# A change to a kernel

A Trainium2 kernel in Tile for eight cores. Each change is traced through the code before it is run; then its result is given, and at the end why.

## The inputs

From the reference program:

~~~python
kernel_name = 'mk_xattn_ffn_d1_seqx_r4_693b3c'
~~~

The reference program's inputs, by name, type and shape, before any split over the cores:

~~~text
x: bfloat16 [8, 512, 256]
ctx_1024: bfloat16 [8, 512, 256]
L0_xattn_Wq: bfloat16 [256, 256]
L0_xattn_Wkv: bfloat16 [256, 512]
L0_xattn_Wout: bfloat16 [256, 256]
L0_xattn_bout: bfloat16 [256]
L0_ffn_q_node_w: bfloat16 [15, 256]
L0_ffn_q_node_b: bfloat16 [15]
L0_ffn_q_w1: bfloat16 [16, 256, 64]
L0_ffn_q_b1: bfloat16 [16, 64]
L0_ffn_q_w2: bfloat16 [16, 64, 256]
L0_ffn_q_b2: bfloat16 [16, 256]
L0_ffn_k_node_w: bfloat16 [15, 256]
L0_ffn_k_node_b: bfloat16 [15]
L0_ffn_k_w1: bfloat16 [16, 256, 64]
L0_ffn_k_b1: bfloat16 [16, 64]
L0_ffn_k_w2: bfloat16 [16, 64, 256]
L0_ffn_k_b2: bfloat16 [16, 256]
L0_ffn_v_node_w: bfloat16 [15, 256]
L0_ffn_v_node_b: bfloat16 [15]
L0_ffn_v_w1: bfloat16 [16, 256, 64]
L0_ffn_v_b1: bfloat16 [16, 64]
L0_ffn_v_w2: bfloat16 [16, 64, 256]
L0_ffn_v_b2: bfloat16 [16, 256]
~~~

## The kernel

This version passes the check below.

~~~python
import numpy as np
import ml_dtypes
from contextlib import ExitStack
from concourse import mybir
import concourse.bass as bass
from concourse.libnrt import CoreAddress
from concourse.replica_groups import get_dma_mask_from_physical, logical_to_physical_core_id
F32 = mybir.dt.float32
BF = mybir.dt.bfloat16
FP = mybir.dt.float16
I32 = mybir.dt.int32
A = mybir.ActivationFunctionType
O = mybir.AluOpType
AX = mybir.AxisListType
PSUM = bass.MemoryType.PSUM
SHIFT = 8.0
DEN_MIN = 2.0 ** -8
DEN_MAX = 60000.0
BIG = float(2.0 ** 100)
TREES = ("q", "k", "v")
ORDER = (1, 0, 2)
def input_shard_spec():
    m = ("core_a", "core_b", "hbm")
    return {"x": (m, None, None), "ctx_1024": (m, None, None)}
def _tree_tables():
    mask = np.zeros((48, 3, 8, 128), np.float32)
    sel = np.zeros((48, 48), np.float32)
    for leaf in range(16):
        cur, col = 0, np.zeros(16, np.float32)
        for lev in range(4):
            bit = (leaf >> (3 - lev)) & 1
            col[cur] = 1.0 if bit else -1.0
            col[15] -= 1.0 if bit else 0.0
            cur = 2 * cur + 1 + bit
        for t in range(3):
            c, half = leaf // 2, leaf % 2
            mask[t * 16:t * 16 + 16, t, c, half * 64:half * 64 + 64] = BIG * col[:, None]
            col3 = col.copy()
            col3[15] += 1.0
            sel[t * 16:t * 16 + 16, t * 16 + leaf] = col3
    return mask.reshape(48, -1), sel
def kernel(tc, ins, outs):
    nc = tc.nc
    bf = ml_dtypes.bfloat16
    mask_np, sel_np = _tree_tables()
    idn = np.zeros((128, 129), np.float32)
    idn[:, 0:128] = np.eye(128)
    idn[:, 128] = -1.0 * (np.arange(128) // 16 % 2 == 1)
    mask_d = nc.inline_tensor(mask_np.astype(bf), name="masktab")
    sel_d = nc.inline_tensor(sel_np.astype(bf), name="seltab")
    idn_d = nc.inline_tensor(idn, name="idn")
    idb_d = nc.inline_tensor(np.eye(128, dtype=bf), name="idb")
    idf_d = nc.inline_tensor(np.eye(128, dtype=np.float16), name="idf")
    with ExitStack() as es:
        es.enter_context(tc.manual_schedule())
        W = es.enter_context(tc.tile_pool(name="w", bufs=1))
        D = es.enter_context(tc.tile_pool(name="d", bufs=1))
        T = es.enter_context(tc.tile_pool(name="t", bufs=2))
        PP = es.enter_context(tc.tile_pool(name="pp", bufs=4))
        psO = es.enter_context(tc.tile_pool(name="psO", bufs=1, space=PSUM))
        psM = es.enter_context(tc.tile_pool(name="psM", bufs=3, space=PSUM))
        psSx = ExitStack()
        psS = psSx.enter_context(tc.tile_pool(name="psS", bufs=1, space=PSUM))
        x = D.tile([128, 4, 256], BF, name="x")
        ctx = D.tile([128, 4, 256], BF, name="ctx")
        idb = W.tile([128, 128], BF, name="idb")
        idf = W.tile([128, 128], FP, name="idf")
        ident = W.tile([128, 129], F32, name="ident")
        wq = W.tile([128, 2, 256], BF, name="wq")
        wkv = W.tile([128, 2, 512], BF, name="wkv")
        wo = W.tile([128, 2, 256], BF, name="wo")
        bo = W.tile([128, 256], BF, name="bo")
        nwt = W.tile([48, 256], BF, name="nwt")
        nb = W.tile([48, 1], BF, name="nb")
        b1r = W.tile([24, 128], BF, name="b1r")
        b2 = W.tile([128, 3, 256], BF, name="b2")
        w1s = W.tile([128, 3, 16, 2, 64], BF, name="w1s")
        w1 = W.tile([128, 3, 2, 16, 64], BF, name="w1")
        w2 = W.tile([128, 3, 8, 256], BF, name="w2")
        mask = W.tile([128, 3, 8, 128], BF, name="mask")
        selw = W.tile([128, 48], BF, name="selw")
        wqd = W.tile([128, 2, 16, 2, 16], BF, name="wqd")
        wkd = W.tile([128, 2, 16, 2, 16], BF, name="wkd")
        V = D.tile([128, 8, 16, 17], FP, name="V")
        gT = D.tile([128, 4, 128], FP, name="gT")
        selT = D.tile([128, 4, 128], FP, name="selT")
        warm = W.tile([128, 512], BF, name="warm")
        epsc = W.tile([128, 1], F32, name="epsc")
        onec = W.tile([128, 1], F32, name="onec")
        mhalf = W.tile([128, 4], F32, name="mhalf")
        nc.gpsimd.memset(warm[:], 0.0)
        nc.gpsimd.memset(nwt[:], 0.0)
        nc.gpsimd.memset(nb[:], 1.0)
        xr = ins["x"][0].rearrange("(t p) d -> p t d", p=128)
        nc.sync.dma_start(out=x[:, 0], in_=xr[:, 0])
        nc.scalar.dma_start(out=idb[:], in_=idb_d[:, :])
        nc.sync.dma_start(out=ctx[:], in_=ins["ctx_1024"][0].rearrange("(t p) d -> p t d", p=128))
        nc.scalar.dma_start(out=ident[:], in_=idn_d[:, :])
        nc.sync.dma_start(out=wkv[:], in_=ins["L0_xattn_Wkv"][:, :].rearrange("(p k) n -> p k n", k=2))
        nc.sync.dma_start(out=wq[:], in_=ins["L0_xattn_Wq"][:, :].rearrange("(p k) n -> p k n", k=2))
        nc.sync.dma_start(out=x[:, 1:4], in_=xr[:, 1:4])
        nc.sync.dma_start(out=wo[:], in_=ins["L0_xattn_Wout"][:, :].rearrange("(p k) n -> p k n", k=2))
        nc.sync.dma_start(out=bo[:], in_=ins["L0_xattn_bout"][:].rearrange("(a n) -> a n", a=1).to_broadcast([128, 256]))
        nc.vector.memset(epsc[:], 1e-5)
        nc.vector.memset(mhalf[:], -0.5)
        nc.vector.memset(onec[:], 1.0)
        nc.scalar.preload_act_table_set("natural_log_exp_and_others")
        nc.gpsimd.memset(V[:, :, :, 16:17], 1.0)
        nc.gpsimd.memset(b2[:].bitcast(I32), 0.0)
        nc.gpsimd.memset(selw[:].bitcast(I32), 0.0)
        nc.vector.memset(gT[:].bitcast(I32), 0.0)
        nc.vector.memset(selT[:].bitcast(I32), 0.0)
        nc.gpsimd.memset(mask[:].bitcast(I32), 0.0)
        for t, n in enumerate(TREES):
            nc.sync.dma_start(out=nwt[t * 16:t * 16 + 15, :], in_=ins[f"L0_ffn_{n}_node_w"][:, :])
            nc.sync.dma_start(out=b1r[t * 8:t * 8 + 8, :], in_=ins[f"L0_ffn_{n}_b1"][:, :].rearrange("(c l) h -> c (l h)", l=2))
            with nc.allow_non_contiguous_dma(reason="small bias vectors"):
                nc.sync.dma_start(out=nb[t * 16:t * 16 + 15, :], in_=ins[f"L0_ffn_{n}_node_b"][:].rearrange("(n a) -> n a", a=1))
            nc.sync.dma_start(out=b2[t * 16:t * 16 + 16, t, :], in_=ins[f"L0_ffn_{n}_b2"][:, :])
        nc.sync.dma_start(out=selw[0:48, :], in_=sel_d[:, :])
        nc.sync.dma_start(out=mask[0:48], in_=mask_d[:, :].rearrange("p (t c j) -> p t c j", t=3, c=8))
        for t in ORDER:
            n = TREES[t]
            nc.sync.dma_start(out=w1s[:, t], in_=ins[f"L0_ffn_{n}_w1"][:, :, :].rearrange("l (p k) h -> p l k h", k=2))
            nc.sync.dma_start(out=w2[:, t], in_=ins[f"L0_ffn_{n}_w2"][:, :, :].rearrange("(c l) h o -> (l h) c o", l=2))
        nc.sync.dma_start(out=idf[:], in_=idf_d[:, :])
        pw = psO.tile([128, 512], F32, name="po")
        def keep_warm(n, cols=512):
            for _ in range(n):
                nc.tensor.matmul(pw[:, 0:cols], warm[:, 0:128], warm[:, 0:cols], start=True, stop=True)
        keep_warm(7)
        xnT = D.tile([128, 2, 512], FP, name="xnT")
        xnL = D.tile([128, 2, 512], FP, name="xnL")
        ctxT = D.tile([128, 2, 512], BF, name="ctxT")
        qx = D.tile([128, 4, 512], FP, name="qx")
        kT = D.tile([128, 4, 1024], FP, name="kT")
        nwT = W.tile([128, 2, 48], BF, name="nwT")
        st = D.tile([128, 4, 6], F32, name="st")
        mv = D.tile([128, 4, 2], F32, name="mv")
        lv = D.tile([128, 4], F32, name="lv")
        rs = D.tile([128, 4], F32, name="rs")
        xf = D.tile([128, 4, 256], F32, name="xf")
        xb = D.tile([128, 4, 256], F32, name="xb")
        b1f = W.tile([128, 24], F32, name="b1f")
        nbneg = W.tile([48, 1], F32, name="nbneg")
        wk4 = wkv[:, :, 0:256].rearrange("p k (h d) -> p k h d", h=16)
        wq4 = wq[:].rearrange("p k (h d) -> p k h d", h=16)
        wkg = [[wkd[:, k, 4 * g:4 * g + 4].rearrange("p h u d -> p (h u d)") for k in range(2)] for g in range(4)]
        wqg = [[wqd[:, k, 4 * g:4 * g + 4].rearrange("p h u d -> p (h u d)") for k in range(2)] for g in range(4)]
        def x_stats(t):
            nc.vector.bn_stats(st[:, t, :], x[:, t, :])
        def x_norm(ts):
            for t in ts:
                nc.vector.bn_aggr(mv[:, t, :], st[:, t, :])
            c = slice(ts[0], ts[-1] + 1)
            if ts[0] > 0:
                nc.gpsimd.tensor_scalar(lv[:, c], mv[:, c, 1], 1e-5, 0.0, op0=O.add, op1=O.add)
                nc.gpsimd.tensor_tensor(rs[:, c], lv[:, c], mhalf[:, 0:len(ts)], op=O.pow)
                return
            nc.scalar.activation(lv[:, c], mv[:, c, 1], A.Ln, bias=epsc[:])
            nc.scalar.activation(rs[:, c], lv[:, c], A.Exp, scale=-0.5)
        def x_scale(ts):
            for t in ts:
                nc.vector.tensor_scalar(xf[:, t, :], x[:, t, :], mv[:, t, 0:1], rs[:, t:t + 1], op0=O.subtract, op1=O.mult)
        def copy(eng, out, in_):
            if eng == "act":
                nc.scalar.copy(out, in_)
            else:
                nc.vector.tensor_copy(out, in_)
        def ctx_t(t):
            pt = psM.tile([128, 2, 128], BF, name="pm")
            for k in range(2):
                nc.tensor.transpose(pt[:, k, :], ctx[:, t, k::2], idb[:])
            nc.scalar.copy(ctxT[:, :, t * 128:t * 128 + 128], pt[:])
        def ctx_k(g, eng):
            pk = psM.tile([128, 512], F32, name="pm")
            for k in range(2):
                nc.tensor.matmul(pk[:], wkg[g][k], ctxT[:, k, :], start=(k == 0), stop=(k == 1))
            copy(eng, kT[:, g, 0:512], pk[:])
        def proj_v(kbs, eng):
            ps = psM.tile([128, len(kbs), 256], F32, name="pm")
            for i, kb in enumerate(kbs):
                src = ctxT if kb < 4 else xnT
                c0 = (kb % 4) * 128
                for k in range(2):
                    nc.tensor.matmul(ps[:, i], src[:, k, c0:c0 + 128], wkv[:, k, 256:512], start=(k == 0), stop=(k == 1))
            copy(eng, V[:, kbs[0]:kbs[-1] + 1, :, 0:16], ps[:].rearrange("p k (h d) -> p k h d", h=16))
        def x_t(t, eng):
            c = slice(t * 128, t * 128 + 128)
            pt = psM.tile([128, 2, 128], F32, name="pm")
            for k in range(2):
                nc.tensor.transpose(pt[:, k, :], xf[:, t, k::2], ident[:, 0:128])
            copy(eng, xnT[:, :, c], pt[:])
            nc.vector.tensor_tensor(xnL[:, :, c], pt[:], xnT[:, :, c], op=O.subtract)
        def proj_q(t, g0, ng, eng):
            c = slice(t * 128, t * 128 + 128)
            ps = psM.tile([128, ng, 128], F32, name="pm")
            for g in range(ng):
                for i, (k, src) in enumerate(((0, xnT), (1, xnT), (0, xnL), (1, xnL))):
                    nc.tensor.matmul(ps[:, g, :], wqg[g0 + g][k], src[:, k, c], start=(i == 0), stop=(i == 3))
            qh = T.tile([128, ng, 128], FP, name="qh")
            copy(eng, qh[:], ps[:])
            nc.vector.scalar_tensor_tensor(qx[:, g0:g0 + ng, c], qh[:], ident[:, 128:129], ps[:], op0=O.mult, op1=O.add)
        def proj_k(t, eng):
            c = slice(t * 128, t * 128 + 128)
            pk = psM.tile([128, 4, 128], F32, name="pm")
            for g in range(4):
                for k in range(2):
                    nc.tensor.matmul(pk[:, g, :], wkg[g][k], xnT[:, k, c], start=(k == 0), stop=(k == 1))
            copy(eng, kT[:, :, 512 + t * 128:640 + t * 128], pk[:])
        def small_weights():
            ptn = psM.tile([128, 2, 48], BF, name="pm")
            for k in range(2):
                nc.tensor.transpose(ptn[:, k, :], nwt[:, k::2], idb[0:48, 0:48])
            nc.vector.tensor_copy(nwT[:], ptn[:])
            ptb = psM.tile([128, 24], BF, name="pm")
            nc.tensor.transpose(ptb[:], b1r[:], idb[0:24, 0:24])
            nc.vector.tensor_copy(b1f[:], ptb[:])
            nc.vector.tensor_scalar(nbneg[:], nb[:], -1.0, None, op0=O.mult)
        x_stats(0)
        x_norm([0])
        x_scale([0])
        for u in range(2):
            for k in range(2):
                nc.vector.tensor_copy(wkd[:, k, :, u, :], wk4[:, k])
        for u in range(2):
            for k in range(2):
                nc.vector.tensor_copy(wqd[:, k, :, u, :], wq4[:, k])
        for t in range(4):
            ctx_t(t)
            if t == 1:
                x_t(0, "act")
        keep_warm(2)
        ctx_k(0, "act")
        keep_warm(1)
        x_stats(1)
        x_stats(2)
        proj_q(0, 0, 2, "act")
        x_stats(3)
        proj_q(0, 2, 2, "act")
        x_norm([1, 2, 3])
        x1 = D.tile([128, 4, 256], F32, name="x1")
        q2T = D.tile([128, 2, 512], FP, name="q2T")
        k2T = D.tile([128, 2, 512], FP, name="k2T")
        v2 = D.tile([128, 4, 256], FP, name="v2")
        every = [D.tile([128, 8, 256], BF, name=f"every{t}") for t in range(4)]
        for t in range(4):
            nc.gpsimd.tensor_add(xb[:, t], x[:, t], bo[:])
        for e in every:
            nc.gpsimd.memset(e[:].bitcast(I32), 0.0)
        class Fill:
            pass
        def s_fill(t, units):
            f = Fill()
            f.units = units
            s = psS.tile([128, 4, 4, 128], F32, name="s")
            for u, (g, kb) in enumerate(units):
                for j in range(4):
                    r = 32 * j
                    nc.tensor.matmul(s[:, j, u, :], kT[r:r + 32, g, kb * 128:kb * 128 + 128],
                                     qx[r:r + 32, g, t * 128:t * 128 + 128], start=True, stop=True,
                                     skip_group_check=True)
            f.P = PP.tile([128, 4, 4, 128], FP, name="P")
            nc.scalar.activation(f.P[:], s[:], A.Exp, bias=-SHIFT, scale=0.25)
            if units[0][1] == 4 + t:
                for j in range(4):
                    nc.gpsimd.affine_select(f.P[:, j], f.P[:, j], pattern=[[0, 4], [1, 128]],
                                            compare_op=O.is_ge, fill=0.0, base=0, channel_multiplier=-1)
            return f
        def av(po, f, first):
            for u, (g, kb) in enumerate(f.units):
                for j in range(4):
                    h = 4 * g + j
                    nc.tensor.matmul(po[:, h, :], f.P[:, j, u, :], V[:, kb, h, :], start=(first and u + j == 0), stop=True,
                                     skip_group_check=True)
        stream = []
        for t in range(4):
            if t == 0:
                fills = [[(g, kb) for kb in range(4)] for g in range(4)]
                fills.insert(2, [(g, 4) for g in range(4)])
            else:
                fills = [[(g, kb) for g in range(4)] for kb in range(4 + t)]
                fills.insert(len(fills) - 2, [(g, 4 + t) for g in range(4)])
            for i, units in enumerate(fills):
                stream.append((t, units, i == len(fills) - 3, i == len(fills) - 1))
        tail = [0]
        xTall = D.tile([128, 4, 2, 2, 128], FP, name="xTall")
        dens = D.tile([128, 4, 16], F32, name="dens")
        flag = W.tile([1, 1], I32, name="flag")
        cnt = W.tile([128, 1], F32, name="cnt")
        cnts = W.tile([1, 8, 16], F32, name="cnts")
        mine = W.tile([1, 16], F32, name="mine")
        nc.gpsimd.memset(mine[:], 0.0)
        nc.gpsimd.memset(cnts[:], 0.0)
        def guard():
            ok = W.tile([128, 64], F32, name="ok")
            df = dens[:].rearrange("p t h -> p (t h)")
            nc.vector.tensor_scalar(ok[:], df, DEN_MIN, None, op0=O.is_ge)
            nc.vector.scalar_tensor_tensor(ok[:], df, DEN_MAX, ok[:], op0=O.is_le, op1=O.mult)
            nc.vector.tensor_reduce(cnt[:], ok[:], axis=AX.X, op=O.add)
        def guard_flag():
            pc = psM.tile([1, 1], F32, name="pm")
            nc.tensor.matmul(pc[:], cnt[:], onec[:], start=True, stop=True)
            nc.vector.tensor_copy(mine[0:1, 0:1], pc[:])
        def chain(t, po, check=True):
            yield 0.0, 0.84, 0.0
            rd = T.tile([128, 16], F32, name="rd")
            nc.vector.tensor_scalar(dens[:, t], po[:, :, 16], DEN_MIN / 2, None, op0=O.max)
            nc.vector.reciprocal(rd[:], dens[:, t])
            o = T.tile([128, 16, 16], F32, name="o")
            nc.vector.tensor_tensor(o[:], po[:, :, 0:16], rd[:].unsqueeze(2).to_broadcast([128, 16, 16]), op=O.mult)
            yield 0.43, 0.8, 0.0
            pt = psM.tile([128, 2, 128], F32, name="pm")
            of = o[:].rearrange("p h d -> p (h d)")
            for k in range(2):
                nc.tensor.transpose(pt[:, k, :], of[:, k::2], ident[:, 0:128])
            oT = T.tile([128, 2, 2, 128], FP, name="oT")
            nc.vector.tensor_copy(oT[:, 0], pt[:])
            nc.vector.tensor_tensor(oT[:, 1], pt[:], oT[:, 0], op=O.subtract)
            yield 0.43, 1.2, 0.68
            ps = psM.tile([128, 256], F32, name="pm")
            for i in range(2):
                for k in range(2):
                    nc.tensor.matmul(ps[:], oT[:, i, k, :], wo[:, k, :], start=(i + k == 0), stop=(i + k == 2))
            nc.vector.tensor_tensor(x1[:, t, :], ps[:], xb[:, t, :], op=O.add)
            st2 = T.tile([128, 6], F32, name="st2")
            mv2 = T.tile([128, 2], F32, name="mv2")
            rs2 = T.tile([128, 1], F32, name="rs2")
            nc.vector.bn_stats(st2[:], x1[:, t, :])
            nc.vector.bn_aggr(mv2[:], st2[:])
            nc.vector.tensor_scalar(rs2[:], mv2[:, 1:2], 1e-5, None, op0=O.add)
            nc.gpsimd.tensor_tensor(rs2[:], rs2[:], mhalf[:, 0:1], op=O.pow)
            yield 0.0, 0.33, 0.0
            xn2 = T.tile([128, 256], F32, name="xn2")
            nc.vector.tensor_scalar(xn2[:], x1[:, t, :], mv2[:, 0:1], rs2[:], op0=O.subtract, op1=O.mult)
            yield 0.43, 0.8, 0.0
            pt = psM.tile([128, 2, 128], F32, name="pm")
            for k in range(2):
                nc.tensor.transpose(pt[:, k, :], xn2[:, k::2], ident[:, 0:128])
            xT = xTall[:, t]
            nc.vector.tensor_copy(xT[:, 0], pt[:])
            nc.vector.tensor_tensor(xT[:, 1], pt[:], xT[:, 0], op=O.subtract)
            yield 0.22, 0.26, 0.0
            ps = psM.tile([48, 128], F32, name="pm")
            for i in range(2):
                for k in range(2):
                    nc.tensor.matmul(ps[:], nwT[:, k, :], xT[:, i, k, :], start=(i + k == 0), stop=(i + k == 2))
            nc.vector.tensor_scalar(gT[0:48, t, :], ps[:], nbneg[:], None, op0=O.is_ge)
            yield 0.06, 0.2, 0.0
            ps = psM.tile([48, 128], F32, name="pm")
            nc.tensor.matmul(ps[:], selw[:], gT[:, t, :], start=True, stop=True)
            nc.vector.tensor_scalar(selT[0:48, t, :], ps[:], 0.0, None, op0=O.max)
            if t == 3 and check:
                guard()
        def ffn(t, order):
            tok = slice(t * 128, t * 128 + 128)
            xT = xTall[:, t]
            hids = {}
            def l1(tr):
                hid = T.tile([128, 8, 128], FP, name="hid", bufs=3)
                hids[tr] = hid
                for g in range(2):
                    for i in range(4):
                        yield 0.165, (0.95 if i == 3 else 0.0), i == 0
                        if i == 0:
                            ph = psM.tile([128, 4, 128], F32, name="pm")
                        c = 4 * g + i
                        nc.tensor.matmul(ph[:, i, :], mask[:, tr, c, :], gT[:, t, :], start=True, stop=False)
                        for k in range(2):
                            nc.tensor.matmul(ph[:, i, :], w1[:, tr, k, 2 * c:2 * c + 2, :].rearrange("p l h -> p (l h)"),
                                             xT[:, 0, k, :], start=False, stop=(k == 1))
                    if tail[0] == 2 or (tail[0] == 1 and g == 1):
                        for i in range(4):
                            c = 4 * g + i
                            nc.scalar.activation(hid[:, c, :], ph[:, i, :], A.Relu, bias=b1f[:, 8 * tr + c:8 * tr + c + 1])
                    else:
                        hb = T.tile([128, 4, 128], FP, name="hb")
                        nc.vector.scalar_tensor_tensor(hb[:], ph[:], -30000.0,
                                                       b1f[:, 8 * tr + 4 * g:8 * tr + 4 * g + 4].unsqueeze(2).to_broadcast([128, 4, 128]),
                                                       op0=O.max, op1=O.add)
                        nc.vector.tensor_scalar(hid[:, 4 * g:4 * g + 4, :], hb[:], 0.0, None, op0=O.max)
            def l2(tr):
                hid = hids[tr]
                for half in range(2):
                    yield 0.48, (0.35 if half else 0.0), half == 0
                    if tr < 2:
                        if half == 0:
                            pq = psM.tile([128, 2, 128], F32, name="pm")
                        nc.tensor.matmul(pq[:, half, :], b2[:, tr, half * 128:half * 128 + 128], selT[:, t, :], start=True, stop=False)
                        for c in range(8):
                            nc.tensor.matmul(pq[:, half, :], w2[:, tr, c, half * 128:half * 128 + 128], hid[:, c, :],
                                             start=False, stop=(c == 7))
                    else:
                        if half == 0:
                            pq = psM.tile([128, 256], F32, name="pm")
                            nc.tensor.matmul(pq[:], selT[:, t, :], b2[:, 2, :], start=True, stop=False)
                        for c in range(4 * half, 4 * half + 4):
                            nc.tensor.matmul(pq[:], hid[:, c, :], w2[:, 2, c, :], start=False, stop=(c == 7))
                if tr < 2:
                    nc.vector.tensor_copy((q2T if tr == 0 else k2T)[:, :, tok], pq[:])
                else:
                    nc.vector.tensor_copy(v2[:, t, :], pq[:])
            a, b, c = order
            yield from l1(a)
            yield from l1(b)
            yield from l2(a)
            if t == 3:
                yield from l2(b)
                yield from l1(c)
            else:
                yield from l1(c)
                yield from l2(b)
            yield from l2(c)
        heavy = []
        chains = []
        class Steps:
            def __init__(self, gen):
                self.gen = gen
                self.cost = next(gen)
            def emit(self):
                self.cost = next(self.gen, None)
            def some(self, n):
                for _ in range(n):
                    self.emit()
        class Clock:
            now = dve = act = exp_end = chain_at = 0.0
            evicted = [0.0] * 3
            def heavy_start(self, step):
                return max(self.now, self.evicted[-3] + 0.06) if step.cost[2] else self.now
            def pick(self, slot):
                for step in heavy:
                    if gate.get(step, 0) <= slot:
                        return step
                return None
            def heavy(self, step):
                pe, dve, alloc = step.cost[0:3]
                self.now = self.heavy_start(step) + pe
                if dve < 0:
                    self.act = max(self.act, self.exp_end, self.now + 0.1) - dve
                    self.evicted.append(self.act)
                elif dve > 0:
                    self.dve = max(self.dve, self.now + 0.1) + dve
                    self.evicted.append(self.dve)
                step.emit()
                if step.cost is None:
                    heavy.remove(step)
            def chain(self):
                step = chains[0]
                pe, dve, post = step.cost
                self.now = max(self.now, self.chain_at if pe else 0.0)
                if pe:
                    self.now = max(self.now, self.evicted[-3] + 0.06) + pe
                self.dve = max(self.dve, self.now + 0.1, self.chain_at) + dve
                if pe:
                    self.evicted.append(self.dve)
                self.chain_at = self.dve + post + 0.08
                step.emit()
                if step.cost is None:
                    chains.pop(0)
        clk, gate = Clock(), {}
        def early0():
            yield 0.43, 0.35, True
            ctx_k(1, "dve")
            yield 0.43, 0.7, True
            proj_k(0, "dve")
            x_scale([1])
            yield 0.43, -0.5, True
            ctx_k(2, "act")
            yield 0.43, 0.35, True
            proj_v([0, 1], "dve")
            yield 0.43, -0.5, True
            proj_v([2, 3], "act")
        def early1():
            yield 0.43, 0.8, True
            x_t(1, "dve")
            yield 0.43, -0.5, True
            ctx_k(3, "act")
        def early2():
            yield 0.22, 0.7, True
            proj_v([4], "dve")
            x_scale([2])
            yield 0.43, 0.83, True
            proj_q(1, 0, 2, "dve")
        def early3():
            yield 0.43, 1.2, True
            proj_q(1, 2, 2, "dve")
            x_scale([3])
        def single(pe, dve, fn, *args):
            yield pe, dve, True
            fn(*args)
        plan = [(0, early0()), (1, early1()), (2, early2()), (3, early3()),
                (4, single(0.43, -0.5, proj_k, 1, "act")), (4, single(0.43, 0.8, x_t, 2, "dve")),
                (5, single(0.22, 0.3, proj_v, [5], "dve")),
                (5, single(0.43, 0.83, proj_q, 2, 0, 2, "dve")), (6, single(0.43, 0.83, proj_q, 2, 2, 2, "dve")),
                (6, single(0.1, 0.3, small_weights)),
                (7, single(0.43, -0.5, proj_k, 2, "act")), (8, single(0.43, 0.8, x_t, 3, "dve")),
                (8, single(0.22, 0.3, proj_v, [6], "dve")),
                (9, single(0.43, 0.83, proj_q, 3, 0, 2, "dve")),
                (9, single(0.43, 0.83, proj_q, 3, 2, 2, "dve")),
                (10, single(0.43, -0.5, proj_k, 3, "act")),
                (10, single(0.22, 0.3, proj_v, [7], "dve"))]
        for slot, gen in plan:
            heavy.append(Steps(gen))
            gate[heavy[-1]] = slot
        held, ready, po = [], [], {}
        def do_av(item):
            t, f, last = item
            first = t not in po
            if first:
                po[t] = psO.tile([128, 16, 17], F32, name="po")
            av(po[t], f, first)
            if last:
                chains.append(Steps(chained(t)))
                clk.chain_at = clk.now
        def chained(t):
            yield from chain(t, po[t])
            heavy.append(Steps(ffn(t, ORDER)))
        for i, (t, units, is_diag, is_last) in enumerate(stream):
            f = s_fill(t, units)
            clk.now = max(clk.now, clk.exp_end + 0.08) + 0.42
            clk.exp_end = max(clk.now + 0.08, clk.act) + 1.76 + (0.3 if i == 0 else 0.0)
            avs = ready
            ready = [(t, f, is_last)]
            if is_diag:
                held, ready = [(t, f, False)], []
            elif is_last:
                avs, held = avs + held, []
            for item in avs:
                had = len(chains)
                do_av(item)
                clk.now += 0.5
                if len(chains) > had == 0:
                    clk.chain()
            if i == 0:
                for _ in range(5):
                    clk.heavy(heavy[0])
            limit = clk.exp_end - 0.02
            while clk.now < limit:
                if chains and (chains[0].cost[0] == 0 or clk.chain_at <= clk.now):
                    if clk.now + chains[0].cost[0] <= limit + 0.1:
                        clk.chain()
                        continue
                step = clk.pick(i)
                if step is not None and clk.heavy_start(step) + step.cost[0] <= limit + 0.1:
                    clk.heavy(step)
                elif chains and clk.chain_at + chains[0].cost[0] <= limit:
                    clk.chain()
                else:
                    n = int((limit - clk.now) / 0.3)
                    if n > 0:
                        pd = psM.tile([128, 512], F32, name="pm")
                        for _ in range(n):
                            nc.tensor.matmul(pd[:], warm[:, 0:128], warm[:], start=True, stop=True)
                    break
            if i in (1, 4, 7):
                tt = ORDER[i // 3]
                nc.gpsimd.tensor_copy(w1[:, tt].bitcast(I32).rearrange("p k l h -> p l k h"), w1s[:, tt].bitcast(I32))
        for item in ready:
            do_av(item)
            clk.now += 0.55
        psSx.close()
        psT = es.enter_context(tc.tile_pool(name="psT", bufs=4, space=PSUM))
        res = [D.tile([128, 256], BF, name=f"res{t}") for t in range(4)]
        mx = [D.tile([128, 2], F32, name=f"mx{t}") for t in range(4)]
        nm = [D.tile([128, 1], F32, name=f"nm{t}") for t in range(4)]
        sm = [D.tile([128, 1], F32, name=f"sm{t}") for t in range(4)]
        rc = [D.tile([128, 1], F32, name=f"rc{t}") for t in range(4)]
        p2 = [D.tile([128, 512], FP, name=f"p2{t}") for t in range(4)]
        pT = [D.tile([128, 4, 128], FP, name=f"pT{t}") for t in range(4)]
        s2, pa = [None] * 4, [None] * 4
        def scores2(t, c0, c1, reduce=True):
            if s2[t] is None:
                s2[t] = psT.tile([128, 512], F32, name="s2")
            for oc in range(2):
                nc.tensor.matmul(s2[t][:, c0:c1], q2T[:, oc, t * 128:t * 128 + 128], k2T[:, oc, c0:c1],
                                 start=(oc == 0), stop=(oc == 1))
            if reduce:
                reduce2(t, c0, c1)
        def reduce2(t, c0, c1):
            i = 0 if c0 == 0 else 1
            nc.vector.tensor_reduce(mx[t][:, i:i + 1], s2[t][:, c0:c1], axis=AX.X, op=O.max)
        def negmax2(t, split=True):
            if split and t < 3:
                nc.vector.tensor_scalar(nm[t][:], mx[t][:, 0:1], mx[t][:, 1:2], -1.0 / 16, op0=O.max, op1=O.mult)
            else:
                nc.vector.tensor_scalar(nm[t][:], mx[t][:, 0:1], -1.0 / 16, None, op0=O.mult)
        def exp2(t):
            nc.scalar.activation(p2[t][:], s2[t][:], A.Exp, bias=nm[t][:], scale=1.0 / 16, accum_out=sm[t][:])
        def finish2(t):
            nc.vector.scalar_tensor_tensor(res[t][:], pa[t][:], rc[t][:], x1[:, t, :], op0=O.mult, op1=O.add)
        def transpose2(t, eng):
            pt = psM.tile([128, 4, 128], FP, name="pm")
            for kb in range(4):
                nc.tensor.transpose(pt[:, kb, :], p2[t][:, kb * 128:kb * 128 + 128], idf[:])
            copy(eng, pT[t][:], pt[:])
        def av2(t, kbs):
            if pa[t] is None:
                pa[t] = psT.tile([128, 256], F32, name="s2")
            for kb in kbs:
                nc.tensor.matmul(pa[t][:], pT[t][:, kb, :], v2[:, kb, :], start=(kb == 0), stop=(kb == 3))
        def scores2_early():
            for t in range(3):
                yield 0.32, 0.47, True
                scores2(t, 0, 384)
        comm = ExitStack()
        heavy.append(Steps(scores2_early()))
        tail[0] = 2
        while chains:
            step = clk.pick(99)
            if chains[0].cost[0] and clk.now < clk.chain_at and step is not None:
                clk.heavy(step)
            else:
                clk.chain()
        last = heavy.pop()
        while heavy:
            clk.heavy(heavy[0])
        tail[0] = 1
        steps = last.some
        cc = comm.enter_context(tc.collective(replica_groups=[list(range(8))],
                                              shared_outs=[cnts[:]] + [e[:] for e in every], sems=5))
        steps(8)
        guard_flag()
        inc = cc.remote_dma_broadcast_einops(cnts[:], mine[:], remote_sem=cc.sems[4], repeat="R p f -> S p R f")
        cc.wait_inc(cc.sems[4], inc, acquire=[cnts[:]])
        steps(8)
        steps(4)
        steps(2)
        for t in range(2):
            scores2(t, 384, 512)
        for t in range(2):
            negmax2(t)
        exp2(0)
        exp2(1)
        steps(6)
        transpose2(0, "dve")
        scores2(2, 384, 512)
        negmax2(2)
        scores2(3, 0, 512)
        negmax2(3)
        transpose2(1, "dve")
        exp2(2)
        exp2(3)
        av2(0, range(3))
        steps(1)
        steps(1)
        av2(1, range(3))
        transpose2(2, "act")
        for t in range(4):
            nc.vector.reciprocal(rc[t][:], sm[t][:])
        av2(0, [3])
        finish2(0)
        av2(1, [3])
        finish2(1)
        transpose2(3, "act")
        av2(2, range(4))
        finish2(2)
        av2(3, range(4))
        finish2(3)
        safe = W.tile([1, 1], F32, name="safe")
        nc.vector.tensor_reduce(safe[:], cnts[:, :, 0], axis=AX.X, op=O.add)
        nc.vector.tensor_scalar(flag[:], safe[:], 8 * 8192 - 0.5, None, op0=O.is_lt)
        def store(t):
            eng = nc.sync if t % 2 == 0 else nc.scalar
            eng.dma_start(out=outs[0][:, t * 128:t * 128 + 128, :].rearrange("r p f -> p r f"), in_=every[t][:])
        for arm in tc.SwitchCoreId([mybir.EngineType.Pool], n=128):
            rank = arm.logical % 8
            chip = [logical_to_physical_core_id(arm.logical - rank + r, arm.node_id_4) for r in range(8)]
            masks = [get_dma_mask_from_physical(c, chip[0]) for c in chip]
            root = CoreAddress.from_physical(chip[0])
            for t in range(4):
                cc.remote_dma(every[t][:, rank, :], res[t][:], remote_sem=cc.sems[t], pid=root.pnc,
                              routing_id=root.rid, dma_engine_mask=masks[rank])
                if rank == 0:
                    cc.wait_inc(cc.sems[t], sum(m.bit_count() for m in masks), acquire=[every[t][:]])
        comm.close()
        for t in range(4):
            store(t)
        unsafe = nc.values_load(flag[0:1, 0:1], min_val=0, max_val=1)
        with tc.If(unsafe != 0, preferred_fallthrough_block=True, label="exact"):
            for t in range(4):
                nkb = 5 + t
                negm = T.tile([128, 128], F32, name="negm")
                nc.vector.memset(negm[:], 0.0)
                for h in range(16):
                    g, r = h // 4, 32 * (h % 4)
                    lq = qx[r:r + 32, g, t * 128:t * 128 + 128]
                    hm = T.tile([128, 3], F32, name="hm")
                    nk = (nkb - 1) * 128
                    parts = [(0, 512)] + ([(512, nk)] if nk > 512 else [])
                    for i, (c0, c1) in enumerate(parts):
                        sq = psT.tile([128, 512], F32, name="s2")
                        nc.tensor.matmul(sq[:, 0:c1 - c0], lq, kT[r:r + 32, g, c0:c1], start=True, stop=True)
                        nc.vector.tensor_reduce(hm[:, i:i + 1], sq[:, 0:c1 - c0], axis=AX.X, op=O.max)
                    sq = psT.tile([128, 128], F32, name="s2")
                    nc.tensor.matmul(sq[:], lq, kT[r:r + 32, g, nk:nk + 128], start=True, stop=True)
                    sd = T.tile([128, 128], F32, name="sd")
                    nc.vector.tensor_copy(sd[:], sq[:])
                    nc.gpsimd.affine_select(sd[:], sd[:], pattern=[[-1, 128]], compare_op=O.is_ge, fill=-3.0e38,
                                            base=0, channel_multiplier=1)
                    n = len(parts)
                    nc.vector.tensor_reduce(hm[:, n:n + 1], sd[:], axis=AX.X, op=O.max)
                    nc.vector.tensor_reduce(negm[:, h:h + 1], hm[:, 0:n + 1], axis=AX.X, op=O.max, negate=True)
                pt = psM.tile([128, 128], F32, name="pm")
                nc.tensor.transpose(pt[:], negm[:], ident[:, 0:128])
                nmT = T.tile([128, 128], F32, name="nmT")
                nc.vector.tensor_copy(nmT[:], pt[:])
                po = psO.tile([128, 16, 17], F32, name="po")
                for h in range(16):
                    g, r = h // 4, 32 * (h % 4)
                    for b0 in range(0, nkb, 4):
                        nb_ = min(4, nkb - b0)
                        sT = psT.tile([128, 4, 128], F32, name="s2")
                        for b in range(nb_):
                            kb = b0 + b
                            nc.tensor.matmul(sT[:, b, :], ident[:, h:h + 1].to_broadcast([128, 128]), nmT[:],
                                             start=(b == 0), stop=False, skip_group_check=True)
                        for b in range(nb_):
                            kb = b0 + b
                            nc.tensor.matmul(sT[:, b, :], kT[r:r + 32, g, kb * 128:kb * 128 + 128],
                                             qx[r:r + 32, g, t * 128:t * 128 + 128], start=False, stop=True,
                                             skip_group_check=True)
                        P = PP.tile([128, 4, 128], FP, name="P")
                        nc.scalar.activation(P[:, 0:nb_], sT[:, 0:nb_], A.Exp, scale=0.25)
                        if b0 + nb_ == nkb:
                            nc.gpsimd.affine_select(P[:, nb_ - 1], P[:, nb_ - 1], pattern=[[1, 128]],
                                                    compare_op=O.is_ge, fill=0.0, base=0, channel_multiplier=-1)
                        for b in range(nb_):
                            nc.tensor.matmul(po[:, h, :], P[:, b, :], V[:, b0 + b, h, :], start=(h + b0 + b == 0), stop=True,
                                             skip_group_check=True)
                for _ in chain(t, po, False):
                    pass
                for _ in ffn(t, ORDER):
                    pass
            for t in range(4):
                s2[t], pa[t] = None, None
            for t in range(4):
                scores2(t, 0, 512)
                negmax2(t, False)
                exp2(t)
                transpose2(t, "dve")
                nc.vector.reciprocal(rc[t][:], sm[t][:])
            for t in range(4):
                av2(t, range(4))
                finish2(t)
            with tc.collective(replica_groups=[list(range(8))], shared_outs=[e[:] for e in every], sems=4) as cc:
                for t in range(4):
                    inc = cc.remote_dma_broadcast_einops(every[t][:], res[t][:], remote_sem=cc.sems[t],
                                                         repeat="R p f -> S p R f")
                for t in range(4):
                    cc.wait_inc(cc.sems[t], inc, acquire=[every[t][:]])
            for t in range(4):
                store(t)
~~~

## The check

Each version is built for the chip and then run in the instruction-level simulator with its race detector on. The run must end, and the outputs must be finite and agree with the reference within bounds. A version can fail by a data race, a semaphore race, a deadlock, NaN or inf, wrong values, a read of memory that it has not written, or a refusal by the build. The simulator fills memory that was never written with NaN and refuses most reads of bytes that still belong to an earlier tile. Tile gives a tile its slot at its first write; tiles of one tag take their slots in the order in which the code first writes them, while other ready work may be reordered; a deadlock over slots is found when the kernel is built.

## Change 1, to the kernel above

~~~diff
--- before.py
+++ after.py
@@ -209,10 +209,12 @@
                     nc.tensor.matmul(pk[:, g, :], wkg[g][k], xnT[:, k, c], start=(k == 0), stop=(k == 1))
             copy(eng, kT[:, :, 512 + t * 128:640 + t * 128], pk[:])
         def small_weights():
+            yield 0.1, 0.15, True
             ptn = psM.tile([128, 2, 48], BF, name="pm")
             for k in range(2):
                 nc.tensor.transpose(ptn[:, k, :], nwt[:, k::2], idb[0:48, 0:48])
             nc.vector.tensor_copy(nwT[:], ptn[:])
+            yield 0.05, 0.25, True
             ptb = psM.tile([128, 24], BF, name="pm")
             nc.tensor.transpose(ptb[:], b1r[:], idb[0:24, 0:24])
             nc.vector.tensor_copy(b1f[:], ptb[:])
@@ -309,7 +311,7 @@
             nc.vector.reciprocal(rd[:], dens[:, t])
             o = T.tile([128, 16, 16], F32, name="o")
             nc.vector.tensor_tensor(o[:], po[:, :, 0:16], rd[:].unsqueeze(2).to_broadcast([128, 16, 16]), op=O.mult)
-            yield 0.43, 0.8, 0.0
+            yield 0.37, 0.8, 0.0
             pt = psM.tile([128, 2, 128], F32, name="pm")
             of = o[:].rearrange("p h d -> p (h d)")
             for k in range(2):
@@ -317,7 +319,7 @@
             oT = T.tile([128, 2, 2, 128], FP, name="oT")
             nc.vector.tensor_copy(oT[:, 0], pt[:])
             nc.vector.tensor_tensor(oT[:, 1], pt[:], oT[:, 0], op=O.subtract)
-            yield 0.43, 1.2, 0.68
+            yield 0.4, 1.2, 0.68
             ps = psM.tile([128, 256], F32, name="pm")
             for i in range(2):
                 for k in range(2):
@@ -333,14 +335,14 @@
             yield 0.0, 0.33, 0.0
             xn2 = T.tile([128, 256], F32, name="xn2")
             nc.vector.tensor_scalar(xn2[:], x1[:, t, :], mv2[:, 0:1], rs2[:], op0=O.subtract, op1=O.mult)
-            yield 0.43, 0.8, 0.0
+            yield 0.37, 0.8, 0.0
             pt = psM.tile([128, 2, 128], F32, name="pm")
             for k in range(2):
                 nc.tensor.transpose(pt[:, k, :], xn2[:, k::2], ident[:, 0:128])
             xT = xTall[:, t]
             nc.vector.tensor_copy(xT[:, 0], pt[:])
             nc.vector.tensor_tensor(xT[:, 1], pt[:], xT[:, 0], op=O.subtract)
-            yield 0.22, 0.26, 0.0
+            yield 0.28, 0.26, 0.0
             ps = psM.tile([48, 128], F32, name="pm")
             for i in range(2):
                 for k in range(2):
@@ -361,7 +363,7 @@
                 hids[tr] = hid
                 for g in range(2):
                     for i in range(4):
-                        yield 0.165, (0.95 if i == 3 else 0.0), i == 0
+                        yield 0.2, (0.0 if i < 3 else -1.0 if tail[0] else 0.95), i == 0
                         if i == 0:
                             ph = psM.tile([128, 4, 128], F32, name="pm")
                         c = 4 * g + i
@@ -382,7 +384,7 @@
             def l2(tr):
                 hid = hids[tr]
                 for half in range(2):
-                    yield 0.48, (0.35 if half else 0.0), half == 0
+                    yield 0.59, (0.35 if half else 0.0), half == 0
                     if tr < 2:
                         if half == 0:
                             pq = psM.tile([128, 2, 128], F32, name="pm")
@@ -440,7 +442,7 @@
                     self.evicted.append(self.act)
                 elif dve > 0:
                     self.dve = max(self.dve, self.now + 0.1) + dve
-                    self.evicted.append(self.dve)
+                    self.evicted.append(self.dve - (0.28 if dve == 0.95 else 0.0))
                 step.emit()
                 if step.cost is None:
                     heavy.remove(step)
@@ -459,46 +461,45 @@
                     chains.pop(0)
         clk, gate = Clock(), {}
         def early0():
-            yield 0.43, 0.35, True
+            yield 0.53, 0.35, True
             ctx_k(1, "dve")
-            yield 0.43, 0.7, True
+            yield 0.53, 0.7, True
             proj_k(0, "dve")
             x_scale([1])
-            yield 0.43, -0.5, True
+            yield 0.53, -0.5, True
             ctx_k(2, "act")
-            yield 0.43, 0.35, True
+            yield 0.53, 0.35, True
             proj_v([0, 1], "dve")
-            yield 0.43, -0.5, True
+            yield 0.53, -0.5, True
             proj_v([2, 3], "act")
         def early1():
-            yield 0.43, 0.8, True
+            yield 0.37, 0.8, True
             x_t(1, "dve")
-            yield 0.43, -0.5, True
+            yield 0.53, -0.5, True
             ctx_k(3, "act")
         def early2():
-            yield 0.22, 0.7, True
+            yield 0.27, 0.7, True
             proj_v([4], "dve")
             x_scale([2])
-            yield 0.43, 0.83, True
+            yield 0.53, 0.83, True
             proj_q(1, 0, 2, "dve")
         def early3():
-            yield 0.43, 1.2, True
+            yield 0.53, 1.2, True
             proj_q(1, 2, 2, "dve")
             x_scale([3])
         def single(pe, dve, fn, *args):
             yield pe, dve, True
             fn(*args)
-        plan = [(0, early0()), (1, early1()), (2, early2()), (3, early3()),
-                (4, single(0.43, -0.5, proj_k, 1, "act")), (4, single(0.43, 0.8, x_t, 2, "dve")),
-                (5, single(0.22, 0.3, proj_v, [5], "dve")),
-                (5, single(0.43, 0.83, proj_q, 2, 0, 2, "dve")), (6, single(0.43, 0.83, proj_q, 2, 2, 2, "dve")),
-                (6, single(0.1, 0.3, small_weights)),
-                (7, single(0.43, -0.5, proj_k, 2, "act")), (8, single(0.43, 0.8, x_t, 3, "dve")),
-                (8, single(0.22, 0.3, proj_v, [6], "dve")),
-                (9, single(0.43, 0.83, proj_q, 3, 0, 2, "dve")),
-                (9, single(0.43, 0.83, proj_q, 3, 2, 2, "dve")),
-                (10, single(0.43, -0.5, proj_k, 3, "act")),
-                (10, single(0.22, 0.3, proj_v, [7], "dve"))]
+        plan = [(0, early0()), (1, early1()), (2, early2()), (3, early3()), (3, small_weights()),
+                (4, single(0.53, -0.5, proj_k, 1, "act")), (4, single(0.37, 0.8, x_t, 2, "dve")),
+                (5, single(0.27, 0.3, proj_v, [5], "dve")),
+                (5, single(0.53, 0.83, proj_q, 2, 0, 2, "dve")), (6, single(0.53, 0.83, proj_q, 2, 2, 2, "dve")),
+                (7, single(0.53, -0.5, proj_k, 2, "act")), (8, single(0.37, 0.8, x_t, 3, "dve")),
+                (8, single(0.27, 0.3, proj_v, [6], "dve")),
+                (9, single(0.53, 0.83, proj_q, 3, 0, 2, "dve")),
+                (9, single(0.53, 0.83, proj_q, 3, 2, 2, "dve")),
+                (10, single(0.53, -0.5, proj_k, 3, "act")),
+                (10, single(0.27, 0.3, proj_v, [7], "dve"))]
         for slot, gen in plan:
             heavy.append(Steps(gen))
             gate[heavy[-1]] = slot
@@ -536,14 +537,14 @@
                     clk.heavy(heavy[0])
             limit = clk.exp_end - 0.02
             while clk.now < limit:
-                if chains and (chains[0].cost[0] == 0 or clk.chain_at <= clk.now):
+                if chains and clk.chain_at <= max(clk.now, clk.dve):
                     if clk.now + chains[0].cost[0] <= limit + 0.1:
                         clk.chain()
                         continue
                 step = clk.pick(i)
                 if step is not None and clk.heavy_start(step) + step.cost[0] <= limit + 0.1:
                     clk.heavy(step)
-                elif chains and clk.chain_at + chains[0].cost[0] <= limit:
+                elif chains and (chains[0].cost[0] == 0 or clk.chain_at + chains[0].cost[0] <= limit):
                     clk.chain()
                 else:
                     n = int((limit - clk.now) / 0.3)
@@ -600,14 +601,14 @@
                 nc.tensor.matmul(pa[t][:], pT[t][:, kb, :], v2[:, kb, :], start=(kb == 0), stop=(kb == 3))
         def scores2_early():
             for t in range(3):
-                yield 0.32, 0.47, True
-                scores2(t, 0, 384)
+                yield 0.4, 0.0, False
+                scores2(t, 0, 384, False)
         comm = ExitStack()
         heavy.append(Steps(scores2_early()))
         tail[0] = 2
         while chains:
             step = clk.pick(99)
-            if chains[0].cost[0] and clk.now < clk.chain_at and step is not None:
+            if clk.now + 0.1 < clk.chain_at and step is not None:
                 clk.heavy(step)
             else:
                 clk.chain()
@@ -623,6 +624,8 @@
         inc = cc.remote_dma_broadcast_einops(cnts[:], mine[:], remote_sem=cc.sems[4], repeat="R p f -> S p R f")
         cc.wait_inc(cc.sems[4], inc, acquire=[cnts[:]])
         steps(8)
+        for t in range(3):
+            reduce2(t, 0, 384)
         steps(4)
         steps(2)
         for t in range(2):
@@ -640,16 +643,14 @@
         transpose2(1, "dve")
         exp2(2)
         exp2(3)
+        steps(2)
         av2(0, range(3))
-        steps(1)
-        steps(1)
-        av2(1, range(3))
-        transpose2(2, "act")
         for t in range(4):
             nc.vector.reciprocal(rc[t][:], sm[t][:])
         av2(0, [3])
         finish2(0)
-        av2(1, [3])
+        transpose2(2, "act")
+        av2(1, range(4))
         finish2(1)
         transpose2(3, "act")
         av2(2, range(4))
~~~

### Trace

1. The diff, in order.
- `small_weights` becomes a generator with two yields. It touches `nwT`, `b1f`, `nbneg` and two "pm" tiles.
- The `chain` and `ffn` yields change only their cost tuples.
- `Clock.heavy` appends an eviction time 0.28 lower when `dve == 0.95`.
- The `early*` and `plan` costs change, and `small_weights()` moves to gate 3, after `early3()`.
- The fill loop gets new conditions for `clk.chain()`.
- `scores2_early` passes `reduce=False`. The three `reduce2(t, 0, 384)` calls now follow the second `steps(8)` ("s2" banks, `mx`).
- The `while chains` test changes.
- In the tail, `steps(2)` moves ahead of `av2(0, range(3))`, and `transpose2(2)` and `av2(1)` are regrouped.

2. The clock decides emission order, so a late step could leave `kT`, `qx` or `V` unwritten when `s_fill` or `av` reads it. The stream positions are t=0 at i=0..4 (diagonal i=2), t=1 at 5..10 (diagonal 8), t=2 at 11..17 (diagonal 15) and t=3 at 18..25 (diagonal 23).

3. i=0: `now`=0.5 and `exp_end`=2.64. Five forced heavies run all of `early0`: `ctx_k(1)`, `proj_k(0)`, `x_scale([1])`, `ctx_k(2)` and the two `proj_v`. The clock ends at 3.15 and `early0` is removed, as it has five yields. V blocks 0..3 exist before the first `av` at i=1.

4. i=1: `now` is 3.57, then 4.07 after the `av`; the limit is 5.49. `x_t(1)` runs to 4.44 and `ctx_k(3)` to 4.97 (4.97 ≤ 5.59). `early2` is gated at 2. i=2: 6.51 after the `av`, limit 7.83. `proj_v([4])` runs to 6.78 and `proj_q(1,0)` to 7.31. The diagonal read of kT block 4 was served by `proj_k(0)` at i=0.

5. i=3: `avs` is empty, `now`=8.35, limit 10.17. `proj_q(1,2)` runs to 8.88, then both `small_weights` steps run to 9.03. i=4 reads `kT` group 3, emitted at i=1, and the held `av` reads V block 4, emitted at i=2. After two `av`, `now`=11.69; `proj_k(1)` runs to 12.22 and `x_t(2)` to 12.59.

6. i=5 reads `qx` tile 1, complete since i=3. Its `av` item is the last one of t=0, so chain 0 is made and its first step is emitted at once. That step reads `po[0]` before `po[1]` is first written at i=6, so the single "po" slot can be freed. `proj_v([5])` and the second chain step follow.

7. i=6: `proj_q(2,0)`, the `wo` chain step, then the zero-cost step through the new `elif`. i=7: `proj_q(2,2)` and the fifth chain step. i=8: the diagonal reads `kT` block 5, from `proj_k(1)` at i=4. Then come `proj_k(2)`, the `nwT` step, `x_t(3)` and the last chain step, which appends `ffn(0)`. `nwT` and `nbneg` were emitted at i=3, five positions before use.

8. i=9 has no `av`, so `proj_v([6])` and both `proj_q(3, …)` fit. With the gate-10 entries held, `pick(9)` may then take `ffn(0)`. Its w1 copies were emitted at i=1, 4 and 7. `proj_k(3)` and `proj_v([7])` come first in `heavy` from i=10, against deadlines at i=23 and i=25. No read precedes its writer.

9. Can the fill loop spin? Each turn either advances `now`, or emits a chain step of a finite generator, or breaks. A zero-cost chain step is followed by one with `pe`. It ends.

10. Are the first three `scores2` issued after `ffn(2)`? `scores2_early` is appended after the stream and `pick` takes the first entry, so `ffn(2)` must already be in `heavy`. Chain 2 starts at i=18, with six steps left after its first and eight fills available; chain 0 took i=5..8. `chain_at` is only 0.08 (once 0.76) above `dve`, and each new fill adds at least 0.92 to `now` before the test. A ready chain step therefore comes first in the next fill, and chain 2 ends before i=25 by this estimate. It was not simulated to the end, so a small doubt remains.

11. `last = heavy.pop()` must be `ffn(3)`. Chain 3 is created after the loop and ends in `while chains`, appending last; the loop stops right there. `scores2_early` is either gone or drained by `while heavy`.

12. `ffn(3)` has 8+8+2+2+8+2 = 30 yields. The tail emits 8+8+4+2+6+2 = 30. The last two are `l2(2)`, which ends with the copy into `v2[:, 3]`, now ahead of every `av2`.

13. `reduce2` for t=0..2 reads `s2[t][:, 0:384]`, written by the drained `scores2_early`, and writes `mx[t][:, 0:1]` before `negmax2`. The later `scores2(t, 384, 512)` uses `start=True` in the same bank. The PSUM page of the Trainium skill says such a start clears the written bits, not data; the first group is closed, so nothing is lost. Column 1 comes from the default reduction, and `scores2(3, 0, 512)` still reduces for itself.

14. Slots of "s2" are four: `s2[0..3]`, then `pa[0..3]`. Each `pa[t]` needs the release of an `s2` tile whose last reader is an `exp2`, and all four are emitted before `av2(0, …)`. `reciprocal` for t=3 waits on `exp2(3)`, which needs only `s2[3]` and `nm[3]`. No cycle forms.

15. "pm" has three slots. In `ffn` one `ph` or `pq` stays open across yields while chain steps and the filler `pd` open and close others; only one heavy generator is mid-group at a time, save for one-step plan entries that finish within a step. Two slots keep rotating. In the tail, `pq`, then the transposes of 2 and 3, each have their copy emitted in the same call.

16. `av2(1, range(4))` needs `pT[1]`, copied earlier on Vector, and starts at kb=0 with stop at kb=3. `finish2(1)` follows it. `pT[2]` is copied before `av2(2)`, and `pT[3]` before `av2(3)`. Groups of different `pa` tiles lie in different banks.

17. In the exact arm, `chain` and `ffn` are drained with costs ignored, and `scores2(t, 0, 512)` keeps its reduction. `small_weights` is called only in `plan`.

18. Weighing: no operand or engine form is new; the change is emission order and cost estimates. The riskiest access is the early `scores2` read of `q2T` and `k2T` of tile 2, closed by `heavy.append(Steps(ffn(t, ORDER)))` running before `heavy.append(Steps(scores2_early()))`. The forecast is a pass.

Verdict before the run: it passes the check (chance of passing: 91 in 100).

### Result

The version passed the check.

## Why change 1 passed

A near version read memory that it had not written, or went out of bounds:

~~~text
concourse.bass_interp.WorkerFailure: Worker process crashed during simulation: 1 (exit code 1), 2 (exit code 1), 3 (exit code 1), 4 (exit code 1), 5 (exit code 1), 6 (exit code 1), 7 (exit code 1), 8 (exit code 1)
Worker 1 raised RuntimeError: Attempt to read data for sbuf tensor nbneg_208 (id: 46) accessed memory that's uninitialized
(The other workers' errors are in this exception's `raised`, and on stderr.)
~~~

From that version to this one:

~~~diff
--- before.py
+++ after.py
@@ -491,9 +491,8 @@
             yield pe, dve, True
             fn(*args)
-        plan = [(0, early0()), (1, early1()), (2, early2()), (3, early3()),
+        plan = [(0, early0()), (1, early1()), (2, early2()), (3, early3()), (3, small_weights()),
                 (4, single(0.53, -0.5, proj_k, 1, "act")), (4, single(0.37, 0.8, x_t, 2, "dve")),
                 (5, single(0.27, 0.3, proj_v, [5], "dve")),
                 (5, single(0.53, 0.83, proj_q, 2, 0, 2, "dve")), (6, single(0.53, 0.83, proj_q, 2, 2, 2, "dve")),
-                (7, small_weights()),
                 (7, single(0.53, -0.5, proj_k, 2, "act")), (8, single(0.37, 0.8, x_t, 3, "dve")),
                 (8, single(0.27, 0.3, proj_v, [6], "dve")),
~~~

What could most easily have broken is the order between `small_weights` and chain 0. Host code fixes emission order, so the chain step with `nc.vector.tensor_scalar(gT[0:48, t, :], ps[:], nbneg[:], None, op0=O.is_ge)` must be emitted after the second `small_weights` body. Splitting that function in two lets a chain step fall between the halves.

In this version `(3, small_weights())` puts both halves at i=3, ending at `now` 9.03. Chain 0 is only created at i=5, and its `nbneg` step comes at i=8.

The near version differs only in `(7, small_weights())`. By a hand count of its clock (not run), i=7 ends at 20.07, past the limit of 19.53, with neither half emitted. At i=8 the first half goes out and raises `clk.dve` from 21.25 to 21.40. `chain_at` is 21.33, so `clk.chain_at <= max(clk.now, clk.dve)` holds and the chain step is emitted ahead of the second half. `nwT` is written by then and `nbneg` is not. The message names exactly `nbneg`, which fits. The rule comes from the check and the message: most reads of never-written SBUF are refused, this one of `nbneg` included.

In the original kernel `small_weights` was a single unsplit step at gate 6.

On a chip. No chip run of this version is shown, and a pass in the simulator leaves that open.

The trace in hindsight. Steps 5 and 7 decided it: both halves at i=3, the `nbneg` reader at i=8, five positions later. Recounting the clock from i=0 to i=8 gives the trace's printed values. The final step ranked another access as riskiest; the near run shows that `nbneg` was the fragile one, though step 7 had closed it.

Step 10 is false in "each new fill adds at least 0.92 to `now`": the fill after a diagonal has no `av`, as step 8 says of i=9, so at i=24 the guaranteed addition is 0.42. Its inference that a chain step "therefore comes first in the next fill" does not follow either, because `clk.dve` can run ahead of `now`: at i=6, 7 and 8 `chain_at` is 15.90, 19.70 and 21.33 against a `now` of 15.87, 18.21 and 20.99, and step 7 itself lists a heavy step before the chain step in each. Step 10 also left open whether chain 2 ends within the stream. The pass shows that no unwritten `q2T` or `k2T` was read there.

To carry over. When a setup step in a clock-driven emission plan is split or moved, count the clock to the first reader of each tile it writes, and check whether the reader's condition can become true between the two halves.
